# Two-layer relational graph convolution with a residual and row normalization

A Trainium2 kernel in Tile, and a series of changes to it. Each change is traced through the code, then its result is given.

Edges are taken in tiles of 128; gpsimd gathers source rows by indirect DMA, VectorE builds weighted one-hot matrices in `hots`, and TensorE multiplies the two to sum messages per destination window in PSUM. Layer 1 also sums the layer-2 messages whose sources are already finished, so `layer_2` handles the plain bunches, then the regrouped remaining edges, and adds each bunch's window from a PSUM bank into `acc2`. Deferred work sits in `Later` lists (`jobs`, `todo`, `between`), which run callbacks once the tile count `i` reaches their time, in the order in which they were queued. For each block of nodes `finish` transposes the sums (`turned_rows`), adds the residual and takes statistics (`measured`), then normalizes and stores to `out` (`scaled`). Tile derives every semaphore from program order and accesses, while rotating buffers such as `banks` and `os_` are chosen by `next_of`; a flag computed on the chip accompanies a slower general path.

## The inputs

The reference program's inputs, by name, type and shape:

~~~text
x: float32 [12500, 128]
src: int32 [200000]
dst: int32 [200000]
edge_attr_42: float32 [200000, 42]
edge_weight: float32 [200000]
node_vec: float32 [12500]
L0_gnn_w_rel1: float32 [10, 128, 128]
L0_gnn_root1: float32 [128, 128]
L0_gnn_b1: float32 [128]
L0_gnn_w_rel2: float32 [10, 128, 128]
L0_gnn_root2: float32 [128, 128]
L0_gnn_b2: float32 [128]
~~~

## The kernel

This version passes the check below. Parts that the changes do not touch are left out, as marked.

~~~python
from contextlib import ExitStack
import concourse.bass as bass
import concourse.tile as tile
from concourse import bass_isa, mybir
from concourse.bass import ds
from concourse.masks import make_identity
from concourse._compat import with_exitstack
F32 = mybir.dt.float32
BF16 = mybir.dt.bfloat16
I32 = mybir.dt.int32
AF = mybir.ActivationFunctionType
ALU = mybir.AluOpType
AX = mybir.AxisListType
PSUM = bass.MemoryType.PSUM
DRAM = bass.MemoryType.DRAM
DVE = mybir.EngineType.DVE
SP = mybir.EngineType.SP
P = 128
NREL = 10
EMB = 16
RS = 32
WN = 12
KW = NREL * WN
WMAX = 120
GROUPS = ((4, 38.6), (2, 20.8))
G = 16
QB = 4
GB = 6
OB = 7
GQ = 8
GB2 = 8
AHEAD = 1
BEHIND = 2
LAND = 2
DB = 8
Q = 32
L = 40
CT = 128
YB = 512
RN = 2 * YB
RT = 11
REACH = 560
SIGMAS = 4.25
BN = 2 * P
KSEEN = (3, 43)
KGAP = 44
HB = 4
SPLIT = 64
LEAD = 40
RUSH = 32
LAST = 40
READY = 5
NEAR = 4
GAPW = 112
LOW = 1 << 13
TOPN = (1 << 14) - 1
OFF = 80
EDGE = 2 * OFF + WN
RW = RN + EDGE
W = 128
GT = 125
EPS = 1e-5
FAR = 1 << 20
@with_exitstack
def rgcn_resnorm_kernel(ctx: ExitStack, tc: tile.TileContext, x, src, dst, attr, w_rel1, root1, b1,
                        w_rel2, root2, b2, out):
    nc = tc.nc
    N, C = x.shape
    E = src.shape[0]
    D = attr.shape[1]
    CE = CT * P
    NT = -(-E // P)
    NCH = -(-NT // CT)
    parts = [(t, min(QB, NT - t)) for t in range(0, NT, QB)]
    NPT = len(parts)
    CP = CT // QB
    NPAD = N + W
# ... lines 78 to 81 left out
    NBLK = len(starts)
    ranges = [[(a, b - a) for a, b in zip(starts, starts[1:] + [N])]]
    def done_after(k):
        if k == NBLK - 1:
            return NT
        f = starts[k + 1] / N
        t = int((E * f + 5 * (E * f * (1 - f)) ** 0.5) / P) + 2
        if t >= NT:
            return NT
        return min(a + n for a, n in parts if a + n >= t)
    HALF = NT * P - E
    STEP = P * N // E
# ... lines 94 to 98 left out
    def finished_in(k):
        return -(-done_after(k) // QB) - 1 + BEHIND
    K0, K1 = KSEEN
    seen_from = {k: QB * (finished_in(k) + READY) for k in range(K0, K1 + 1)}
    NR = min(P - 1, 1 + (NT - seen_from[K0]) // RT)
    T0 = NT - RT * NR
    NX = T0 + RT
    ER = RT * P
    assert NR < P and 0 < T0 and NX <= 2 * CT and ER < 2048 and 2048 * LOW <= 1 << 24
    assert all(seen_from[k] < seen_from[k + 1] and starts[k + 2] - starts[k + 1] == BN for k in range(K0, K1))
    def limit_of(t):
        return starts[max((k for k in seen_from if seen_from[k] <= t), default=K0) + 1] if t >= NX else starts[KGAP + 1]
# ... lines 111 to 114 left out
    def extents(a, b, base):
        to, at = [], base
        for r in range(a, b):
            m, d = sum(mean[a:r]), (SIGMAS ** 2 * sum(var[a:r])) ** 0.5
            e, g = sum(mean[a:r + 1]), (SIGMAS ** 2 * sum(var[a:r + 1])) ** 0.5
            to.append((max(base, int(base + m - d) - 1), int(base + e + g) + 3))
        return to
    def row_width(r):
        return int(max(11.6 / dense[t] for t in range(r * RT, r * RT + RT)) + 1.99) if r else GAPW
    def rows_at(u, at):
        rs = [r for r, (lo, hi) in at.items() if lo < u * P + P and hi > u * P]
        return (min(rs), max(rs)) if rs else (max(at), max(at))
    def nodes_at(u, at):
        a, b = rows_at(u, at)
        return STEP * (T0 + RT * a) - OFF, min(N - 1, STEP * (T0 + RT * (b + 1)) + OFF + WN)
    sections, slots, extent = [], 0, [{}, {}]
    for l, (a, last) in enumerate(((0, SPLIT), (SPLIT, NR))):
# ... lines 132 to 144 left out
        if not l:
            UX = slots // P
    NT2 = slots // P
    def floor_of(t):
        return starts[sum(done_after(k) <= t for k in range(NBLK - 1))]
    def bounds(t):
        return max(0, t * STEP - OFF, floor_of(t)), min(N - 1, t * STEP + OFF)
    def bounds2(u):
        return nodes_at(u, extent[u >= UX])
    def width2(u):
        a, b = rows_at(u, extent[u >= UX])
        w = max(row_width(r) for r in range(a, b + 1))
        assert w <= WMAX
        return w
    def group_at(u, end):
        for n, m in GROUPS:
            if u % P + n <= P and u + n <= end:
# ... lines 162 to 173 left out
    const = ctx.enter_context(tc.tile_pool(name="const", bufs=1))
    dram = ctx.enter_context(tc.tile_pool(name="dram", bufs=1, space=DRAM))
    fin = ctx.enter_context(tc.tile_pool(name="fin", bufs=1))
    small = ctx.enter_context(tc.tile_pool(name="small", bufs=2))
    ps_f = ctx.enter_context(tc.tile_pool(name="ps_f", bufs=2, space=PSUM))
    hD = dram.tile([N, C], F32, name="hD")
    hT = dram.tile([C, N], F32, name="hT")
    XH = dram.tile([2 * N, 2 * C], F32, name="XH")
    YD = dram.tile([(N + 1) * NREL, C], F32, name="YD")
    by_node = YD.rearrange("(n r) c -> n (r c)", r=NREL)
    SD = dram.tile([C, NREL, N], F32, name="SD")
    KD = dram.tile([1, L + NT * P + L], F32, name="KD")
    CN = dram.tile([1, NT * P], F32, name="CN")
    counts = dram.tile([RS, NPAD], F32, name="counts")
    fast = ctx.enter_context(ExitStack())
    keep = fast.enter_context(tc.tile_pool(name="keep", bufs=1))
    rows_ = fast.enter_context(tc.tile_pool(name="rows", bufs=2))
    lasting = fast.enter_context(tc.tile_pool(name="lasting", bufs=1))
    gathers = [lasting.tile([P, GQ * C], F32, name=f"g{i}") for i in range(GB)]
    hots_ = [lasting.tile([P, YB], F32, name=f"oh{i}") for i in range(OB)]
    staged = [lasting.tile([P, HB * C], F32, name=f"ys{i}") for i in range(2)]
    turn_of_ = {"g": 0, "oh": 0, "ys": 0}
    def next_of(kind, of):
        turn_of_[kind] += 1
        return of[(turn_of_[kind] - 1) % len(of)]
    first_layer = ExitStack()
    ps_z = first_layer.enter_context(tc.tile_pool(name="ps_z", bufs=1, space=PSUM))
    ps_c = first_layer.enter_context(tc.tile_pool(name="ps_c", bufs=1, space=PSUM))
    prep = first_layer.enter_context(tc.tile_pool(name="prep", bufs=1))
    eqp = first_layer.enter_context(tc.tile_pool(name="eqp", bufs=2))
    ident = const.tile([P, P], F32, name="ident")
    make_identity(nc, ident)
    idxE = keep.tile([P, NT], I32, name="idxE")
    keyE = keep.tile([P, NT], F32, name="keyE")
    wE = keep.tile([P, NT], F32, name="wE")
    moved = keep.tile([P, 2 * G], I32, name="moved")
    movedf = keep.tile([P, 2 * G], F32, name="movedf")
    cc = keep.tile([P, 2, NREL, RW], F32, name="cc")
    def chunk_rows(c):
        return min(CT, NT - c * CT)
# ... lines 214 to 223 left out
    def early(c, ins):
        if c < 1:
            tc.keep_in_program_order(ins)
            if first_index:
                tc.add_manual_dep(ins.ins, first_index.ins.name, behind, reason="the first gather waits for it")
        return ins
    def later(ins):
        for f in ahead:
            tc.add_manual_dep(ins.ins, f.ins.name, behind, reason="the first counts wait for it")
    def turned(t, c, shift=0):
        t0 = max(0, c * CT - shift)
        p = c * CT + chunk_rows(c) - t0
        p = min(p, CT - shift if c == 0 else CT) if c < NCH - 1 else p
        pt = ps_f.tile([P, YB], F32, name="pf")
        nc.tensor.transpose(pt[:, :p], t[:p], ident[:p, :p])
        return pt, t0, p
    def to_edges(to, at, c):
        pt, t0, p = at
        return early(c, nc.vector.tensor_copy(to[:, t0:t0 + p], pt[:, :p]))
    def sources_in(c):
        p = chunk_rows(c)
        s_i = prep.tile([P, P], I32, name="s_i")
        rows_from(s_i, src, c, 0, P)
        return s_i
    def sources_turned(c, s_i):
        p = chunk_rows(c)
        s_f = prep.tile([P, P], F32, name="s_f")
        early(c, nc.vector.tensor_copy(s_f[:p], s_i[:p]))
        return turned(s_f, c)
    def sources(c):
        return to_edges(idxE, sources_turned(c, sources_in(c)), c)
    ahead = []
    first_index = sources(0)
    columns = const.tile([P, W], F32, name="columns")
# ... lines 258 to 260 left out
    pads = const.tile([P, L + 1], I32, name="pads")
    nc.gpsimd.iota(pads, pattern=[[1, L + 1]], base=FAR, channel_multiplier=0)
    lane = const.tile([P, P], F32, name="lane")
    nc.gpsimd.iota(lane, pattern=[[1, P]], base=0, channel_multiplier=P,
                   allow_small_or_imprecise_dtypes=True)
    even = keep.tile([NCH, CT], F32, name="even")
    nc.gpsimd.iota(even, pattern=[[STEP, CT]], base=0, channel_multiplier=STEP * CT,
                   allow_small_or_imprecise_dtypes=True)
    place = const.tile([P, 1], F32, name="place")
    nc.gpsimd.iota(place, pattern=[[0, 1]], base=0, channel_multiplier=1, allow_small_or_imprecise_dtypes=True)
    low = const.tile([P, 1], F32, name="low")
    nc.gpsimd.iota(low, pattern=[[0, 1]], base=16 * (STEP * T0 - OFF), channel_multiplier=16 * STEP * RT,
                   allow_small_or_imprecise_dtypes=True)
    riota = const.tile([P, NREL], F32, name="riota")
    nc.vector.tensor_scalar(riota, iota[:, :NREL], -1.0, float(NREL), op0=ALU.mult, op1=ALU.add)
    bank = ps_c.tile([P, YB], F32, name="bank")
    at = [0]
    def in_bank(n):
        at[0] += n
        assert at[0] <= YB
        return bank[:, at[0] - n:at[0]]
# ... lines 282 to 284 left out
    identb = const.tile([P, P], BF16, name="identb")
    nc.vector.tensor_copy(identb, ident)
    eps = const.tile([P, 1], F32, name="eps")
    nc.vector.memset(eps, EPS)
    own = const.tile([P, P], F32, name="own")
# ... lines 290 to 293 left out
    fl = const.tile([P, 1], F32, name="fl")
    nc.vector.memset(fl, 0.0)
    negs = const.tile([1, HALF], F32, name="negs")
# ... lines 297 to 299 left out
    flag_i = const.tile([1, 1], I32, name="flag_i")
    b_i = keep.tile([NCH, CT], I32, name="b_i")
    b_r = keep.tile([NCH, CT], I32, name="b_r")
# ... lines 303 to 307 left out
    def places():
        off = keep.tile([NCH, CT], F32, name="off")
        early(0, nc.vector.tensor_tensor(off, b_i, even, op=ALU.subtract))
        b_f = keep.tile([NCH, CT], F32, name="b_f")
        lows = keep.tile([NCH, CT], F32, name="lows")
# ... lines 313 to 330 left out
        lap_of = keep.tile([NCH, CT], I32, name="lap_of")
# ... lines 332 to 337 left out
        worst = keep.tile([NCH, 1], F32, name="worst")
        nc.vector.tensor_reduce(worst, off, axis=AX.X, op=ALU.max)
        nc.vector.tensor_tensor(fl[:NCH], fl[:NCH], worst, op=ALU.max)
    limit = keep.tile([P, RT], F32, name="limit")
    rooms = keep.tile([P, 2], F32, name="rooms")
    some = keep.tile([P, 1], F32, name="some")
    def more(to, r, by):
        nc.vector.tensor_scalar(some, place, r - 0.5, float(by), op0=ALU.is_gt, op1=ALU.mult)
        nc.vector.tensor_tensor(to, to, some, op=ALU.add)
    def row_limits():
        tiles = keep.tile([P, RT], F32, name="tiles")
# ... lines 349 to 367 left out
    def shifted_rows(a, b, limit):
        nc.vector.tensor_scalar(moved[:, :b - a], idxE[:, a:b], limit - 0.5, float(N), op0=ALU.is_lt, op1=ALU.mult)
        nc.vector.tensor_tensor(idxE[:, a:b], idxE[:, a:b], moved[:, :b - a], op=ALU.add)
# ... lines 371 to 384 left out
    reach_of = [keep.tile([P, NC2], F32, name=f"reach{i}") for i in range(2)]
    first_of = keep.tile([P, 1], F32, name="first_of")
    high = keep.tile([P, 1], F32, name="high")
    def tile_limits():
        u = keep.tile([P, NC2], F32, name="u")
# ... lines 390 to 413 left out
    def weights_in():
        for l, (wr, ro, bi) in enumerate(((w_rel1, root1, b1), (w_rel2, root2, b2))):
            t = const.tile([P, NREL, C], F32, name=f"w{l}")
            later(nc.sync.dma_start(t, wr.rearrange("r d o -> d r o")))
            wsb.append(t)
            t = const.tile([P, C], F32, name=f"root{l}")
            later(nc.sync.dma_start(t, ro))
            rsb.append(t)
            t = const.tile([P, 1], F32, name=f"b{l}")
            later(nc.sync.dma_start(t, bi.rearrange("(c o) -> c o", o=1)))
            bsb.append(t)
    def argmax(c, ty, v, p, n, pool, ri, top):
        early(c, nc.vector.tensor_reduce(top[:p], v, axis=AX.X, op=ALU.max))
        eq = pool.tile([P, n, NREL], F32, name="eq")
# ... lines 428 to 431 left out
    def attributes_in(c, q):
        p = chunk_rows(c)
        n = p - 1 if c == NCH - 1 else p
        m = prep.tile([P, Q * D], F32, name=f"m{q % 2}")
# ... lines 436 to 441 left out
    def types_in(c):
        p = chunk_rows(c)
        last = c == NCH - 1
        d_i = prep.tile([P, P + L + 1], I32, name="d_i")
# ... lines 446 to 452 left out
        return d_i, prep.tile([P, P], F32, name="ty"), [attributes_in(c, q) for q in range(2)]
    def types_part(c, got, q):
        p = chunk_rows(c)
        argmax(c, got[1][:p, q * Q:(q + 1) * Q], got[2][q][:p].rearrange("p (j d) -> p j d", d=D)[:, :, EMB:EMB + NREL],
               p, Q, prep, riotaP, topP[q % 2])
        if q + 2 < P // Q:
            got[2].append(attributes_in(c, q + 2))
    def types_out(c, got):
# ... lines 461 to 464 left out
        d_f = prep.tile([P, P + L + 1], F32, name="d_f")
        early(c, nc.vector.tensor_copy(d_f[:p], d_i[:p]))
        k = prep.tile([P, P], F32, name="k")
# ... lines 468 to 473 left out
    def keys_turned(c, got, d_f):
        p = chunk_rows(c)
        key = prep.tile([P, P], F32, name="key")
        nc.vector.tensor_scalar(key[:p], d_f[:p, :P], d_f[:p, 0:1], None, op0=ALU.subtract)
        nc.vector.scalar_tensor_tensor(key[:p], got[1][:p], float(WN), key[:p], op0=ALU.mult, op1=ALU.add)
        return turned(key, c)
    def checked(c, d_f):
        p = chunk_rows(c)
        bad = prep.tile([P, P], F32, name="bad")
        far = prep.tile([P, P], F32, name="far")
# ... lines 484 to 486 left out
        f = prep.tile([P, 2], F32, name="f")
# ... lines 488 to 492 left out
    def window_of(c):
        t0 = max(0, c * CT - 1)
        p = min(NT, (c + 1) * CT - 1) - t0 if c < NCH - 1 else NT - t0
        return t0, p, p - 1 if c == NCH - 1 else p
    def keys_in(c):
        t0, p, n = window_of(c)
        kh = prep.tile([P, P + 2 * L], F32, name="kh")
# ... lines 500 to 505 left out
    def same(c, kh, d):
        p = window_of(c)[1]
        R = P + L
        if d == 1:
            nc.vector.tensor_copy(kpP[:p], kh[:p])
        eq = eqp.tile([P, DB, R], BF16, name="eqb")
# ... lines 512 to 514 left out
    def summed_up(c, eq, d, pc):
        p = window_of(c)[1]
        R = P + L
        if d == 1:
            pc = ps_f.tile([P, 4, P], F32, name="pf")
# ... lines 520 to 524 left out
    def weights_turned(c, held):
        t0, p, n = window_of(c)
        pc = held.pop()
        cn = prep.tile([P, P], F32, name="cn")
        wp = prep.tile([P, P], F32, name="wp")
# ... lines 530 to 539 left out
    def weights_out(c, at):
        to_edges(wE, at, c)
    def prepared(c):
# ... lines 543 to 577 left out
        weights_out(c, at)
    def block(k):
        n0, n = ranges[-1][k]
        return n0, n, [(t, min(P, n - t * P)) for t in range(-(-n // P))]
    def rows_dma(sb, dr, k, store):
        n0, n, _ = block(k)
        full = n // P
        pairs = []
        if full:
            pairs.append((sb[:, :full], dr[n0:n0 + full * P, :].rearrange("(t p) c -> p t c", p=P)))
        if n % P:
            pairs.append((sb[:n % P, full], dr[n0 + full * P:n0 + n, :]))
        for a, b in pairs:
            nc.sync.dma_start(b, a) if store else nc.sync.dma_start(a, b)
    zero = const.tile([P, YB], F32, name="zero")
    home = [prep]
    hbs = {}
    def rows_in(k):
        if home[0] is prep:
            if k == NBLK - 1:
                xb = fin.tile([P, 1, C], F32, name="xbe")
            else:
                hbs[k] = prep.tile([P, 2, 2 * C], F32, name=f"hb{k % 2}")
                xb = hbs[k][:, :, :C]
        else:
            xb = home[0].tile([P, 3, C], F32, name="xb")
        rows_dma(xb, x, k, False)
        return xb
    def features_in(k, l, xb):
        n0, n, subs = block(k)
        last = "e" if k == len(ranges[-1]) - 1 else ""
        fT = fin.tile([P, (len(subs) if last else 3) * P], F32, name="fT" + last)
# ... lines 610 to 612 left out
        pt = ps_f.tile([P, YB], F32, name="pf")
# ... lines 614 to 617 left out
    def summed(fT, k, l):
        n0, n, subs = block(k)
        po = ps_f.tile([P, YB], F32, name="pf")
        nc.tensor.matmul(po[:, :n], rsb[l], fT[:, :n], start=True, stop=False)
        nc.tensor.matmul(po[:, :n], ident, acc[:, n0:n0 + n], start=False, stop=True)
        return shifted(po, k, l)
    def shifted(po, k, l):
        n = block(k)[1]
        tail = {NBLK - 1: "e", NBLK - 2: "d"}.get(k, "")
        a = fin.tile([P, P if tail else 3 * P], F32, name="a" + tail)
        nc.scalar.activation(a[:, :n], po[:, :n], AF.Identity if l else AF.Relu, bias=bsb[l])
        return a
    def block_rows(a, k, l):
        n0, n, subs = block(k)
        pr = ps_f.tile([P, 4, C], F32, name="pf")
        for t, h in subs:
            nc.tensor.transpose(pr[:h, t, :], a[:, t * P:t * P + h], ident)
        if not l:
            nc.sync.dma_start(hT[:, n0:n0 + n], a[:, :n])
            hb = home[0].tile([P, 2, C], F32, name="hb")
# ... lines 638 to 641 left out
    def spans(k):
        n = block(k)[1]
        return [(p, slice(a, b)) for p, a, b in ((P, 0, n // P), (n % P, n // P, -(-n // P))) if p and b > a]
    def normed(k, xb, pr, held=None):
        v = held[0] if held else home[0].tile([P, 3, C], F32, name="v")
        mv = small.tile([P, 4, 2], F32, name="mv")
        rstd = small.tile([P, 4], F32, name="rstd")
# ... lines 649 to 651 left out
        for t, h in subs:
            st = small.tile([P, nc.vector.BN_STATS_DIM], F32, name="st")
# ... lines 654 to 658 left out
        o = held[1] if held else home[0].tile([P, 3, C], F32, name="o")
# ... lines 660 to 663 left out
    HELD = "clamped to a node on the chip"
    def cleared(l, k, h):
        n0, n, _ = block(k)
        o = n0 % RN
        H = NREL // 2
        nc.scalar.activation(cc[:, l, h * H:(h + 1) * H, o:o + n], zero[:, None, :n].to_broadcast([P, H, n]), AF.Copy)
    def sums_stored(k):
        n0, n, _ = block(k)
        o = n0 % RN
        nc.sync.dma_start(SD[:, :, n0:n0 + n], cc[:, 1, :, o:o + n])
    def has_sums(k):
        return starts[k + 1] > bounds(NX)[0] if k + 1 < NBLK else True
    first_sum = starts[min(k for k in range(NBLK) if has_sums(k))]
    def lap_of_tile(t):
        return max(0, t * STEP - OFF) // RN
    def lap_begun(ls):
        nc.scalar.activation(cc[:, ls, :, :EDGE], cc[:, ls, :, RN:], AF.Copy)
    def edge_cleared(ls):
        nc.vector.memset(cc[:, ls, :, RN:], 0.0)
    def projected(k, l, sums, w=None, f=None, po=None):
        n = block(k)[1]
        if po is None:
            po = ps_f.tile([P, YB], F32, name="pf")
# ... lines 687 to 691 left out
    def gathered(g, j, table, idx, n):
        nc.gpsimd.indirect_dma_start(out=g[:, j * C:(j + n) * C], out_offset=None, in_=table,
                                     in_offset=bass.IndirectOffsetOnAxis(ap=idx, axis=0))
    def hots(keys, weights, cols, n, m):
        oh = next_of("oh", hots_)
        for j in range(n):
            nc.vector.tensor_scalar(oh[:, j * m:(j + 1) * m], cols[:, :m], keys[:, j:j + 1], weights[:, j:j + 1],
                                    op0=ALU.is_equal, op1=ALU.mult)
        return oh
    def offsets(row, t0, n, limits, ring=True):
        lims = [limits(t0 + j) for j in range(n)]
        if ring:
# ... lines 704 to 709 left out
        return [nc.s_assert_within(v, a, b, skip_runtime_bounds_check_because="clamped to these nodes on the chip")
                for v, (a, b) in zip(vals, lims)]
    def sum_into(ls, zp, at, off, w):
        m = NREL * w
        if ls.stop - ls.start == 2:
# ... lines 715 to 720 left out
    class Later:
        def __init__(self):
            self.due = []
        def at(self, t, f):
            self.due.append((t, f))
        def run(self, t):
            while True:
                now = [d for d in self.due if d[0] <= t]
                if not now:
                    return
                for d in now:
                    self.due.remove(d)
                    d[1](t)
        def job(self, t, g, unit):
            def step(t):
                wait = next(g, None)
                if wait is not None:
                    self.at(t + wait * unit, step)
            self.at(t, step)
    ALL, ONE, TWO = slice(0, 2), slice(0, 1), slice(1, 2)
    END = 1 << 30
# ... lines 742 to 750 left out
    def layer_1():
# ... lines 752 to 755 left out
        def finish(k, t):
# ... lines 757 to 762 left out
            v = u // 2
            o = block(k)[0] % RN
            po = [projected(k, 0, cc[:, 0, :, o:o + block(k)[1]], rsb[0], fTs[k])]
            both = has_sums(k)
            reused = starts[k] + RN < N
            assert not reused or t + 7 * u <= (starts[k] + RN - OFF - WN) // STEP
            fin_a[k] = shifted(po.pop(), k, 0)
            def projected_rows(b, h, r):
                kept_rows()
                m = min(HB, NREL - r) * C
                yb = yb_ if u else next_of("zp", fixed)
                nc.tensor.matmul(yb[:h, :m], fin_a[k][:, b * P:b * P + h], wsb[1][:, r:r + m // C, :], start=True, stop=True)
                unkept.append(lambda: projected_kept(yb, b, h, r))
            def projected_kept(yb, b, h, r):
                ys = next_of("ys", staged)
                m = min(HB, NREL - r) * C
                nc.scalar.activation(ys[:h, :m], yb[:h, :m], AF.Copy)
# ... lines 780 to 783 left out
            def rows_out(_):
                a = fin_a[k]
                pr = ps_f.tile([P, 4, C], F32, name="pf")
                n0, n, subs = block(k)
                for i, h in subs:
                    nc.tensor.transpose(pr[:h, i, :], a[:, i * P:i * P + h], ident)
                po.append(pr)
            def rows_kept(_):
                pr = po.pop()
                hb = hbs.pop(k)
                for p, s in spans(k):
                    nc.scalar.activation(hb[:p, s, C:], pr[:p, s], AF.Copy)
                rows_dma(hb, XH[N:], k, True)
            def features_kept(_):
                n0, n, _ = block(k)
                nc.sync.dma_start(hT[:, n0:n0 + n], fin_a[k][:, :n])
# ... lines 800 to 822 left out
            if k + 1 < NBLK - 1:
                def fetch(t):
                    xbs[k + 1] = rows_in(k + 1)
                def turn(t):
                    n0, n, subs = block(k + 1)
                    pt = ps_f.tile([P, YB], F32, name="pf")
                    for i, h in subs:
                        nc.tensor.transpose(pt[:, i * P:i * P + h], xbs[k + 1][:h, i, :], ident[:h, :h])
                    po.append(pt)
                def turned_kept(t):
                    n0, n, subs = block(k + 1)
                    pt = po.pop()
                    fTs[k + 1] = fin.tile([P, 3 * P], F32, name="fT")
                    nc.scalar.activation(fTs[k + 1][:, :n], pt[:, :n], AF.Copy)
                todo.at(t + u, fetch)
                w = 2 if k == NBLK - 3 else 5
                todo.at(t + w * u, turn)
                todo.at(t + (w + 1) * u, turned_kept)
        unkept = []
        def kept_rows(_=None):
            if unkept:
                unkept.pop()()
        fin_a = {}
        yb_ = ps_z.tile([P, YB], F32, name="yb")
        xbs[0] = rows_in(0)
        fTs[0] = features_in(0, 0, xbs[0])
        jobs = Later()
# ... lines 850 to 864 left out
            def wipe(t, a=a):
                m = min(YB, NREL * RW - a)
                nc.scalar.activation(cc[:, 1].rearrange("p r n -> p (r n)")[:, a:a + m], zero[:, :m], AF.Copy)
# ... lines 868 to 870 left out
        fixed = [ps_z.tile([P, YB], F32, name=f"zp{i}") for i in range(4)]
        for p in range(-AHEAD, NPT + BEHIND):
# ... lines 873 to 907 left out
            def sums(a, b, then=None):
# ... lines 909 to 913 left out
                if not a and t0 % CT == 0:
                    row = rows_.tile([1, CT], I32, name="row")
# ... lines 916 to 978 left out
    comp = fast.enter_context(tc.tile_pool(name="comp", bufs=1))
    home[0] = comp
    ps_y = fast.enter_context(tc.tile_pool(name="ps_y", bufs=1, space=PSUM))
    banks = [ps_y.tile([P, YB], F32, name=f"zy{i}") for i in range(3)]
    turn_of_["zp"] = 0
    masking = ExitStack()
    ps_m = masking.enter_context(tc.tile_pool(name="ps_m", bufs=1, space=PSUM))
    idxB = comp.tile([P, NT2], I32, name="idxB")
    keyB = comp.tile([P, NT2], F32, name="keyB")
    wB = comp.tile([P, NT2], F32, name="wB")
    rowB = comp.tile([1, NT2], I32, name="rowB")
    mask = ps_m.tile([P, 3 * YB], I32, name="go")
# ... lines 991 to 993 left out
    FIRST = 2 * NREL * RW - N - W
    acc2 = every[:, FIRST:]
    packed = comp.tile([P, -(-NT2 // P), 2 * P], F32, name="packed")
    edge = STEP * (T0 + RT * SPLIT)
    def brought_together(ready, first):
        EW = P + ER
# ... lines 1000 to 1004 left out
        A, X, Y, K, S, V = (spans_[n] for n in "AXYKSV")
        Z = comp.tile([P, P], F32, name="Z")[:NR]
# ... lines 1007 to 1019 left out
        tri = comp.tile([P, P], F32, name="tri")
# ... lines 1021 to 1037 left out
        for a in range(0, RT, 4):
            pt = ps_f.tile([P, YB], F32, name="pf")
# ... lines 1040 to 1058 left out
        f = comp.tile([P, 4], F32, name="fB")
# ... lines 1060 to 1065 left out
        po = ps_f.tile([P, YB], F32, name="pf")
# ... lines 1067 to 1073 left out
        start = comp.tile([P, 4], I32, name="start")
# ... lines 1075 to 1119 left out
        def put(i, c):
# ... lines 1121 to 1131 left out
            pp = ps_f.tile([P, YB], F32, name="pf")
# ... lines 1133 to 1148 left out
    def listed(c):
# ... lines 1150 to 1152 left out
        li = comp.tile([P, P], I32, name="li")
        s_f = comp.tile([P, P], F32, name="bs_f")
        nc.vector.tensor_copy(li[:p], la[:p])
        si = comp.tile([P, P], I32, name="si")
        ki = comp.tile([P, P], I32, name="ki")
        dn = comp.tile([P, P], F32, name="dn")
# ... lines 1159 to 1164 left out
        ps = ps_f.tile([P, YB], F32, name="pf")
        nc.tensor.transpose(ps[:, :p], s_f[:p], ident[:p, :p])
        nc.vector.tensor_scalar(si[:p], ki[:p], 4, None, op0=ALU.arith_shift_right)
        b = comp.tile([P, 4], F32, name="bB")
        key = comp.tile([P, P], F32, name="keyb")
        firsts, lasts = key[0:1], dn[0:1]
        def by_tile(to, vals):
            nc.vector.memset(to, float(vals[0]))
            for i in range(1, p):
                if vals[i] != vals[i - 1]:
                    nc.vector.tensor_scalar(b[:, 3:4], place, i - 0.5, float(vals[i] - vals[i - 1]), op0=ALU.is_gt, op1=ALU.mult)
                    nc.vector.tensor_tensor(to, to, b[:, 3:4], op=ALU.add)
# ... lines 1177 to 1202 left out
        pk = ps_f.tile([P, YB], F32, name="pf")
        nc.tensor.transpose(pk[:, :p], key[:p], ident[:p, :p])
        v = comp.tile([P, P], F32, name="vB")
# ... lines 1206 to 1212 left out
        w = comp.tile([P, P], F32, name="tri")
# ... lines 1214 to 1218 left out
        pw = ps_f.tile([P, YB], F32, name="pf")
# ... lines 1220 to 1223 left out
    def flagged():
        pf = ps_f.tile([P, YB], F32, name="pf")
        nc.tensor.transpose(pf[0:1, :P], fl, ident)
        flag_f = const.tile([1, 1], F32, name="flag_f")
        nc.vector.tensor_reduce(flag_f, pf[0:1, :P], axis=AX.X, op=ALU.max)
        nc.vector.tensor_copy(flag_i, flag_f)
    def layer_2():
        def units(a, b):
            return [(True, u, n, w) for u, n, w in groups2 if a <= u < b]
# ... lines 1233 to 1256 left out
        NB = len(bunches)
# ... lines 1258 to 1260 left out
        NG = issued[-1]
        def reach(b):
            second, t0, n, w = b
            r = [(bounds2 if second else bounds)(t) for t in range(t0, t0 + n)]
            return min(lo for lo, _ in r), max(hi for _, hi in r) + w
        reaches = [reach(b) for b in bunches]
        TOGETHER = 8
        bank_of, cols, tiles = [], YB, 0
        for p, (second, _, n, w) in enumerate(bunches):
            m = w if second else n * w
            if cols + m > YB or tiles + n > TOGETHER or p in (plain - 3, plain) or p >= NB - 4:
                bank_of.append((bank_of[-1][0] + 1 if bank_of else 0, 0))
                cols, tiles = m, n
            else:
                bank_of.append((bank_of[-1][0], cols))
                cols, tiles = cols + m, tiles + n
        cuts = list(range(0, N, BN)) + [a for a in range(0, N, P) if abs(a - edge) < BN]
        cuts = sorted(set(cuts))
        ranges.append([(a, b - a) for a, b in zip(cuts, cuts[1:] + [N])])
        NB2 = len(cuts)
        touching = [[p for p, (lo, hi) in enumerate(reaches) if lo < a + n and hi > a] for a, n in ranges[-1]]
        done_at = [1 + max(t) for t in touching]
        first_at = [min(t) for t in touching]
        AH, BE = 3, 2
        todo, jobs, between = Later(), Later(), Later()
        finals = sorted(range(NB2), key=lambda k: (done_at[k], k))
        heavy = [k for k in finals if block(k)[0] + block(k)[1] > first_sum]
        opening = issued[plain - AH]
        due_at = [issued[max(0, first_at[k] - AH - 2)] for k in range(NB2)]
        for j, k in enumerate(heavy):
            due_at[k] = min(due_at[k], opening + 12 * j - 12)
        begin = sorted(range(NB2), key=lambda k: (due_at[k], k))
        xs = [comp.tile([P, 2, C], F32, name=f"x{i}") for i in range(3)]
        vs = [every[:, FIRST - 4 * BN:FIRST - 3 * BN].rearrange("p (t c) -> p t c", c=C)]
        os_ = [comp.tile([P, 2, C], F32, name=f"o{i}") for i in range(2)]
# ... lines 1296 to 1300 left out
        def features_in_turn(j):
            if j < NB2:
                k = begin[j]
                n0, n, _ = block(k)
                fTs[k] = next_of("h", hs)
                nc.sync.dma_start(fTs[k][:, :n], hT[:, n0:n0 + n])
        def begun(j):
            k = begin[j]
            n0, n, _ = block(k)
            po = ps_f.tile([P, YB], F32, name="pf")
            nc.tensor.matmul(po[:, :n], rsb[1], fTs.pop(k)[:, :n], start=True, stop=True)
            nc.scalar.activation(acc2[:, n0:n0 + n], po[:, :n], AF.Identity, bias=bsb[1])
            features_in_turn(j + 3)
        def rows_in_turn(j):
            if j < NB2:
                xbs[finals[j]] = xs[j % len(xs)]
                rows_dma(xbs[finals[j]], x, finals[j], False)
        def seen_in(j):
            if j < len(heavy):
                k = heavy[j]
                n0, n, _ = block(k)
                sds[k] = next_of("sd", held)
                nc.sync.dma_start(sds[k][:, :, :n], SD[:, :, n0:n0 + n])
        def seen(j, i):
            k = heavy[j]
            n0, n, _ = block(k)
            po = alone[j % 2]
            def one(r):
                nc.tensor.matmul(po[:, :n], wsb[1][:, r, :], sds[k][:, r, :n], start=(r == 0), stop=(r == NREL - 1))
                if r == NREL - 1:
                    sds.pop(k)
                    seen_in(j + 2)
            def added(_):
                assert k in begin[:begins]
                nc.vector.tensor_tensor(acc2[:, n0:n0 + n], acc2[:, n0:n0 + n], po[:, :n], op=ALU.add)
                whole.add(k)
            for r in range(NREL):
                between.at(i + 2 * r // 3, lambda _, r=r: one(r))
            between.at(i + 20, added)
        free_from, unscaled = [0], []
        def finish(j, i):
            k = finals[j]
            n0, n, subs = block(k)
            assert k in whole or k not in heavy
            held = {}
            def turned_rows(i):
                held["pr"] = pr = ps_f.tile([P, 4, C], F32, name="pf")
                for b, h in subs:
                    nc.tensor.transpose(pr[:h, b, :], acc2[:, n0 + b * P:n0 + b * P + h], ident)
                del pr
                if jobs.due or i >= NG - RUSH:
                    measured(i)
                else:
                    todo.at(i + 9, measured)
            def measured(i):
                while unscaled:
                    unscaled[0](i)
                pr, xb = held.pop("pr"), xbs.pop(k)
                held["v"] = v = next_of("v", vs)
                held["mv"] = mv = small.tile([P, 4, 2], F32, name="mv")
                held["rstd"] = rstd = small.tile([P, 4], F32, name="rstd")
                for p, s in spans(k):
                    nc.vector.tensor_tensor(v[:p, s], pr[:p, s], xb[:p, s], op=ALU.add)
                for b, h in subs:
                    st = small.tile([P, nc.vector.BN_STATS_DIM], F32, name="st")
                    nc.vector.bn_stats(st[:h], v[:h, b, :])
                    nc.vector.bn_aggr(mv[:h, b, :], st[:h])
                for p, s in spans(k):
                    nc.scalar.activation(rstd[:p, s], mv[:p, s, 1], AF.Sqrt, bias=eps[:p])
                rows_in_turn(j + 3)
                unscaled.append(scaled)
                if i < NG - RUSH:
                    todo.at(i + 4, scaled)
                else:
                    scaled(i)
            def scaled(_):
                if scaled not in unscaled:
                    return
                unscaled.remove(scaled)
                v, mv, rstd = (held.pop(a) for a in ("v", "mv", "rstd"))
                o = next_of("o", os_)
                for p, s in spans(k):
                    nc.vector.reciprocal(rstd[:p, s], rstd[:p, s])
                for b, h in subs:
                    nc.vector.tensor_scalar(o[:h, b, :], v[:h, b, :], mv[:h, b, 0:1], rstd[:h, b:b + 1],
                                            op0=ALU.subtract, op1=ALU.mult)
                rows_dma(o, out, k, True)
            if i >= NG - RUSH:
                todo.run(END)
                turned_rows(i)
            else:
                at = max(i + 8, free_from[0])
                free_from[0] = at + 11
                todo.at(at, turned_rows)
        rowP = comp.tile([1, 2 * CT], I32, name="rowP")
        for c in range(2):
# ... lines 1397 to 1402 left out
        def flag_loaded():
            return nc.values_load_multi_w_load_instructions(
                flag_i[0:1, 0:1], min_val=0, max_val=1, skip_runtime_bounds_check_because=HELD)[1][0]
# ... lines 1406 to 1414 left out
        for p in range(-AH, NB + BE):
            if p == plain - AH:
                assert wanted[0] in ready
                masking.close()
                ps_n = fast.enter_context(tc.tile_pool(name="ps_n", bufs=1, space=PSUM))
                banks[:] = [next_of("zp", banks) for _ in banks] + [ps_n.tile([P, YB], F32, name="zq")]
                turn_of_["zp"] = 0
                alone += [ps_n.tile([P, YB], F32, name=f"alone{j}") for j in range(2)]
                for j in range(len(heavy)):
                    seen(j, i + 6 + 12 * j)
            if p + AH < NB:
                second, t0, n, w = bunches[p + AH]
                keys, weights = (keyB, wB) if second else (keyE, wE)
                assert not second or {t0 // P, (t0 + n - 1) // P} <= ready
                ohs[p + AH] = hots(keys[:, t0:t0 + n], weights[:, t0:t0 + n], columns, n, w)
            if p == -AH:
# ... lines 1431 to 1436 left out
            if p < NB:
                second, t0, n, w = bunches[p]
                oh = ohs.pop(p)
                zp, col = zps[p] = (next_of("zp", banks) if not bank_of[p][1] else zps[p - 1][0]), bank_of[p][1]
                for j in range(n):
                    if made % GQ == 0:
                        g = next_of("g", gathers)
                        turn = used_[id(g)] = 1 - used_.get(id(g), 1)
                    at = GQ - 1 - made % GQ if turn else made % GQ
                    made += 1
                    t = t0 + j
# ... lines 1448 to 1452 left out
                for j in range(n):
                    g, at = gs.pop(j)
                    o = col if second else col + j * w
                    nc.tensor.matmul(zp[:, o:o + w], g[:, at * C:(at + 1) * C], oh[:, j * w:(j + 1) * w],
                                     start=not second or j == 0, stop=not second or j == n - 1)
                    between.run(issued[p] + j + 1)
                i = issued[p + 1]
            if flag is None and i >= NG - 28 * QB:
                assert not jobs.due
                flagged()
                flag = i
            elif flag is not None and not flag_value and i >= flag + 20 * QB:
                flag_value.append(flag_loaded())
            jobs.run(i)
            if opened is None and wanted[0] in ready:
                opened = i
                for j in range(2):
                    seen_in(j)
            if p >= NB - 4:
                due = [q for q in sorted(zps) if q < p]
            else:
                due = [q for q in sorted(zps) if bank_of[q][0] <= bank_of[p][0] - 2]
                if p >= plain:
                    due = due[:max(2, sum(bank_of[q][0] <= bank_of[p][0] - 3 for q in due))]
            for q in due:
                second, t0, n, w = bunches[q]
                zp, col = zps.pop(q)
                for j in range(1 if second else n):
                    t = t0 + j
                    if (second, t) not in offs:
                        if second:
                            m = min(GB2, (UX if t < UX else NT2) - t)
                            assert {t // P, (t + m - 1) // P} <= ready
                            vals = offsets(rowB[:, t:t + m], t, m, bounds2, False)
                        else:
                            m = min(GB2, (NX if t >= T0 else T0) - t)
                            vals = offsets(rowP[:, t:t + m], t, m, bounds, False)
                        offs = {k: v for k, v in offs.items() if k[0] and (k[1] >= UX) != (t >= UX)}
                        offs.update({(second, t + d): v for d, v in enumerate(vals)})
                    s = acc2[:, ds(offs[second, t], w)]
                    nc.vector.tensor_tensor(s, s, zp[:, col + j * w:col + (j + 1) * w], op=ALU.add)
            todo.run(i)
            summed_to = min(zps, default=min(p + 1, NB))
            while ended < NB2 and done_at[finals[ended]] <= summed_to and (finals[ended] in whole or finals[ended] not in heavy):
                finish(ended, i)
                ended += 1
        assert not jobs.due and not todo.due and not between.due and ended == NB2
        return flag_value[0]
    flag = layer_2()
    in_order.close()
    fast.close()
    gp = ctx.enter_context(tc.tile_pool(name="gp", bufs=2))
    ga = ctx.enter_context(tc.tile_pool(name="ga", bufs=1))
    home[0] = ga
    gps = ctx.enter_context(tc.tile_pool(name="gps", bufs=1, space=PSUM))
    acc = ga.tile([P, NPAD], F32, name="acc")
    def window(b0, k):
        return nc.s_assert_within(b0 + k * W, 0, N - 1, skip_runtime_bounds_check_because=(
            "a tile's last window starts at or before its greatest node"))
    def relations(ty, dt):
        o = gp.tile([P, RS], dt, name="rel" + ("b" if dt == BF16 else "f"))
        nc.vector.tensor_scalar(o, iota[:, :RS], ty, None, op0=ALU.is_equal)
        return o
    def each_tile(before, stages):
        with tc.For_i(0, E, GT) as e:
            d_i = gp.tile([P, 1], I32, name="gd_i")
            nc.sync.dma_start(d_i[:GT], dst[ds(e, GT)].rearrange("(e o) -> e o", o=1))
            a = gp.tile([P, 1, D], F32, name="ga")
            nc.sync.dma_start(a[:GT, 0], attr[ds(e, GT), :])
            ty = gp.tile([P, 1], F32, name="gty")
            nc.vector.memset(ty, 0.0)
            argmax(2, ty[:GT], a[:GT, :, EMB:EMB + NREL], GT, 1, gp, riota,
                   gp.tile([P, 1], F32, name="gtop"))
            d = gp.tile([P, 1], F32, name="gd")
            mx = gp.tile([P, 2], F32, name="gmx")
# ... lines 1528 to 1532 left out
            gm = gp.tile([P, 2], F32, name="gm")
            nc.gpsimd.partition_all_reduce(gm, mx, P, bass_isa.ReduceOp.max)
            base = gp.tile([P, 1], F32, name="gbase")
            nc.vector.tensor_scalar(base, gm[:, 1:2], -1.0, 0.0, op0=ALU.mult, op1=ALU.max)
            nc.vector.tensor_scalar(base, base, float(N - 1), None, op0=ALU.min)
            bw = gp.tile([P, 2], I32, name="gbw")
            nc.vector.tensor_copy(bw[:, 0:1], base)
            nc.vector.tensor_tensor(d, d, base, op=ALU.subtract)
            span = gp.tile([P, 1], F32, name="gspan")
# ... lines 1542 to 1550 left out
            for body, after in stages:
                dw = gp.tile([P, 1], F32, name="gdw")
# ... lines 1553 to 1558 left out
    def g_count(d, rel, off):
        oh = gp.tile([P, W], BF16, name="gohb")
        nc.vector.tensor_scalar(oh, iota, d, None, op0=ALU.is_equal)
        pc = gps.tile([P, W], F32, name="gpc")
        nc.tensor.matmul(pc[:RS], rel, oh, start=True, stop=True)
        nc.vector.tensor_tensor(acc[:RS, ds(off, W)], acc[:RS, ds(off, W)], pc[:RS], op=ALU.add)
    def g_before(table):
        def before(e, ty):
            rel = relations(ty, F32)
            pt = gps.tile([P, P], F32, name="gpt")
            nc.tensor.transpose(pt[:RS], rel, ident)
            relT = gp.tile([RS, P], F32, name="grelT")
            nc.scalar.activation(relT, pt[:RS], AF.Copy)
            v = gp.tile([P, 1], F32, name="gv")
            nc.vector.memset(v, 0.0)
            s_i = gp.tile([P, 1], I32, name="gs_i")
            nc.sync.dma_start(s_i[:GT], src[ds(e, GT)].rearrange("(e o) -> e o", o=1))
            g = gp.tile([P, C], F32, name="gg")
# ... lines 1577 to 1581 left out
    def g_look(d, st, off):
        relT, v = st[:2]
        cw = gp.tile([RS, W], F32, name="gcw")
        nc.sync.dma_start(cw, counts[:, ds(off, W)])
        pl = gps.tile([P, W], F32, name="gpl")
        nc.tensor.matmul(pl, relT, cw, start=True, stop=True)
        junk = gp.tile([P, W], F32, name="gjunk")
        part = gp.tile([P, 1], F32, name="gpart")
        nc.vector.scalar_tensor_tensor(junk, iota, d, pl, op0=ALU.is_equal, op1=ALU.mult, accum_out=part)
        nc.vector.tensor_tensor(v, v, part, op=ALU.add)
    def g_messages(l):
        def messages(st):
# ... lines 1594 to 1596 left out
            pm = gps.tile([P, C], F32, name="gpm")
            for r in range(NREL):
                vr = gp.tile([P, 1], F32, name="gvr")
                nc.vector.tensor_scalar(vr, ty, float(r), v, op0=ALU.is_equal, op1=ALU.mult)
                gr = gp.tile([P, C], F32, name="ggr")
                nc.vector.tensor_scalar(gr, g, vr, None, op0=ALU.mult)
                pt = gps.tile([P, P], F32, name="gpt")
                nc.tensor.transpose(pt, gr, ident)
                gT = gp.tile([P, P], F32, name="ggT")
                nc.scalar.activation(gT, pt, AF.Copy)
                nc.tensor.matmul(pm, gT, wsb[l][:, r, :], start=(r == 0), stop=(r == NREL - 1))
            ms = gp.tile([P, C], F32, name="gms")
# ... lines 1609 to 1611 left out
    def g_add(d, ms, off):
        oh = gp.tile([P, W], F32, name="gohf")
        nc.vector.tensor_scalar(oh, iota, d, None, op0=ALU.is_equal)
        pc = gps.tile([P, W], F32, name="gpc")
        nc.tensor.matmul(pc, ms, oh, start=True, stop=True)
        nc.vector.tensor_tensor(acc[:, ds(off, W)], acc[:, ds(off, W)], pc, op=ALU.add)
# ... lines 1618 to 1630 left out
_INS = ["x", "src", "dst", "edge_attr_42", "L0_gnn_w_rel1", "L0_gnn_root1", "L0_gnn_b1", "L0_gnn_w_rel2",
        "L0_gnn_root2", "L0_gnn_b2"]
def kernel(**inputs):
# ... lines 1634 to 1640 left out
    for name in _INS:
        a = _np.ascontiguousarray(inputs[name])
        arrays[f"in_{name}_dram"] = a
        args.append(nc.dram_tensor(f"in_{name}_dram", a.shape, _mybir.dt.from_np(a.dtype), kind="ExternalInput").ap())
    shape = _np.shape(inputs["x"])
    args.append(nc.dram_tensor("out_0_dram", shape, _mybir.dt.float32, kind="ExternalOutput").ap())
# ... lines 1647 to 1651 left out
~~~

## The check

Each version is built for the chip and then run in the instruction-level simulator with its race detector on. The run must end, and the outputs must be finite and agree with the reference within bounds. A version can fail by a data race (a PSUM bank conflict among them), a semaphore race, a deadlock, NaN or inf, wrong values, a read of memory that it has not written, or a refusal by the build. The simulator fills memory that was never written with NaN and refuses most reads of bytes that still belong to an earlier tile. Tile gives a tile its slot at its first write; tiles of one tag take their slots in the order in which the code first writes them, while other ready work may be reordered; a deadlock over slots is found when the kernel is built.

## Change 1, to the kernel above

This one passes the check and is taken as given; a later change starts from it.

~~~diff
--- before.py
+++ after.py
@@ -1313,7 +1313,7 @@
             features_in_turn(j + 3)
         def rows_in_turn(j):
             if j < NB2:
-                xbs[finals[j]] = xs[j % len(xs)]
+                xbs[finals[j]] = next_of("x", xs)
                 rows_dma(xbs[finals[j]], x, finals[j], False)
         def seen_in(j):
             if j < len(heavy):
@@ -1324,7 +1324,7 @@
         def seen(j, i):
             k = heavy[j]
             n0, n, _ = block(k)
-            po = alone[j % 2]
+            po = alone[0]
             def one(r):
                 nc.tensor.matmul(po[:, :n], wsb[1][:, r, :], sds[k][:, r, :n], start=(r == 0), stop=(r == NREL - 1))
                 if r == NREL - 1:
@@ -1335,9 +1335,9 @@
                 nc.vector.tensor_tensor(acc2[:, n0:n0 + n], acc2[:, n0:n0 + n], po[:, :n], op=ALU.add)
                 whole.add(k)
             for r in range(NREL):
-                between.at(i + 2 * r // 3, lambda _, r=r: one(r))
-            between.at(i + 20, added)
-        free_from, unscaled = [0], []
+                between.at(i + r // 2, lambda _, r=r: one(r))
+            between.at(i + 10, added)
+        free_from = [0]
         def finish(j, i):
             k = finals[j]
             n0, n, subs = block(k)
@@ -1351,10 +1351,8 @@
                 if jobs.due or i >= NG - RUSH:
                     measured(i)
                 else:
-                    todo.at(i + 9, measured)
+                    todo.at(i + 6, measured)
             def measured(i):
-                while unscaled:
-                    unscaled[0](i)
                 pr, xb = held.pop("pr"), xbs.pop(k)
                 held["v"] = v = next_of("v", vs)
                 held["mv"] = mv = small.tile([P, 4, 2], F32, name="mv")
@@ -1368,15 +1366,11 @@
                 for p, s in spans(k):
                     nc.scalar.activation(rstd[:p, s], mv[:p, s, 1], AF.Sqrt, bias=eps[:p])
                 rows_in_turn(j + 3)
-                unscaled.append(scaled)
                 if i < NG - RUSH:
                     todo.at(i + 4, scaled)
                 else:
                     scaled(i)
             def scaled(_):
-                if scaled not in unscaled:
-                    return
-                unscaled.remove(scaled)
                 v, mv, rstd = (held.pop(a) for a in ("v", "mv", "rstd"))
                 o = next_of("o", os_)
                 for p, s in spans(k):
@@ -1390,7 +1384,7 @@
                 turned_rows(i)
             else:
                 at = max(i + 8, free_from[0])
-                free_from[0] = at + 11
+                free_from[0] = at + 9
                 todo.at(at, turned_rows)
         rowP = comp.tile([1, 2 * CT], I32, name="rowP")
         for c in range(2):
@@ -1417,9 +1411,9 @@
                 assert wanted[0] in ready
                 masking.close()
                 ps_n = fast.enter_context(tc.tile_pool(name="ps_n", bufs=1, space=PSUM))
-                banks[:] = [next_of("zp", banks) for _ in banks] + [ps_n.tile([P, YB], F32, name="zq")]
+                banks[:] = [next_of("zp", banks) for _ in banks] + [ps_n.tile([P, YB], F32, name=f"zq{j}") for j in range(2)]
                 turn_of_["zp"] = 0
-                alone += [ps_n.tile([P, YB], F32, name=f"alone{j}") for j in range(2)]
+                alone.append(ps_n.tile([P, YB], F32, name="alone"))
                 for j in range(len(heavy)):
                     seen(j, i + 6 + 12 * j)
             if p + AH < NB:
@@ -1437,7 +1431,7 @@
             if p < NB:
                 second, t0, n, w = bunches[p]
                 oh = ohs.pop(p)
-                zp, col = zps[p] = (next_of("zp", banks) if not bank_of[p][1] else zps[p - 1][0]), bank_of[p][1]
+                zps[p] = zp = next_of("zp", banks)
                 for j in range(n):
                     if made % GQ == 0:
                         g = next_of("g", gathers)
@@ -1452,7 +1446,7 @@
                     gs[j] = g, at
                 for j in range(n):
                     g, at = gs.pop(j)
-                    o = col if second else col + j * w
+                    o = 0 if second else j * w
                     nc.tensor.matmul(zp[:, o:o + w], g[:, at * C:(at + 1) * C], oh[:, j * w:(j + 1) * w],
                                      start=not second or j == 0, stop=not second or j == n - 1)
                     between.run(issued[p] + j + 1)
@@ -1468,15 +1462,8 @@
                 opened = i
                 for j in range(2):
                     seen_in(j)
-            if p >= NB - 4:
-                due = [q for q in sorted(zps) if q < p]
-            else:
-                due = [q for q in sorted(zps) if bank_of[q][0] <= bank_of[p][0] - 2]
-                if p >= plain:
-                    due = due[:max(2, sum(bank_of[q][0] <= bank_of[p][0] - 3 for q in due))]
-            for q in due:
+            for q in [q for q in sorted(zps) if q <= p - (1 if p >= NB - 4 else BE)]:
                 second, t0, n, w = bunches[q]
-                zp, col = zps.pop(q)
                 for j in range(1 if second else n):
                     t = t0 + j
                     if (second, t) not in offs:
@@ -1490,7 +1477,8 @@
                         offs = {k: v for k, v in offs.items() if k[0] and (k[1] >= UX) != (t >= UX)}
                         offs.update({(second, t + d): v for d, v in enumerate(vals)})
                     s = acc2[:, ds(offs[second, t], w)]
-                    nc.vector.tensor_tensor(s, s, zp[:, col + j * w:col + (j + 1) * w], op=ALU.add)
+                    nc.vector.tensor_tensor(s, s, zps[q][:, j * w:(j + 1) * w], op=ALU.add)
+                del zps[q]
             todo.run(i)
             summed_to = min(zps, default=min(p + 1, NB))
             while ended < NB2 and done_at[finals[ended]] <= summed_to and (finals[ended] in whole or finals[ended] not in heavy):
~~~

## Change 2, on top of change 1

~~~diff
--- before.py
+++ after.py
@@ -49,7 +49,7 @@
 LEAD = 40
 RUSH = 32
 LAST = 40
-READY = 5
+READY = 7
 NEAR = 4
 GAPW = 112
 LOW = 1 << 13
@@ -201,7 +201,8 @@
     ps_c = first_layer.enter_context(tc.tile_pool(name="ps_c", bufs=1, space=PSUM))
     prep = first_layer.enter_context(tc.tile_pool(name="prep", bufs=1))
     eqp = first_layer.enter_context(tc.tile_pool(name="eqp", bufs=2))
-    ident = const.tile([P, P], F32, name="ident")
+    w1_ident = const.tile([P, NREL + 1, C], F32, name="w1")
+    ident = w1_ident[:, NREL, :]
     make_identity(nc, ident)
     idxE = keep.tile([P, NT], I32, name="idxE")
     keyE = keep.tile([P, NT], F32, name="keyE")
@@ -413,7 +414,7 @@
     wsb, rsb, bsb = [], [], []
     def weights_in():
         for l, (wr, ro, bi) in enumerate(((w_rel1, root1, b1), (w_rel2, root2, b2))):
-            t = const.tile([P, NREL, C], F32, name=f"w{l}")
+            t = w1_ident[:, :NREL, :] if l else const.tile([P, NREL, C], F32, name="w0")
             later(nc.sync.dma_start(t, wr.rearrange("r d o -> d r o")))
             wsb.append(t)
             t = const.tile([P, C], F32, name=f"root{l}")
@@ -767,6 +768,9 @@
             reused = starts[k] + RN < N
             assert not reused or t + 7 * u <= (starts[k] + RN - OFF - WN) // STEP
             fin_a[k] = shifted(po.pop(), k, 0)
+            if u and k <= K1:
+                spread(k, t, both, reused)
+                return
             def projected_rows(b, h, r):
                 kept_rows()
                 m = min(HB, NREL - r) * C
@@ -838,6 +842,55 @@
                 w = 2 if k == NBLK - 3 else 5
                 todo.at(t + w * u, turn)
                 todo.at(t + (w + 1) * u, turned_kept)
+        def spread(k, t, both, reused):
+            n0, n, subs = block(k)
+            assert n == BN and len(subs) == 2 and k + 1 < NBLK - 1
+            held = {}
+            def sums_out():
+                if both:
+                    sums_stored(k)
+                xbs[k + 1] = rows_in(k + 1)
+            def unit(b, r):
+                a = fin_a[k][:, b * P:(b + 1) * P]
+                end = r + HB if r + HB < NREL else NREL + 1
+                held[b, r] = yb = yb_ if b != (r > HB) else ps_f.tile([P, YB], F32, name="pf")
+                nc.tensor.matmul(yb[:, :(end - r) * C], a, w1_ident[:, r:end, :], start=True, stop=True)
+            def unit_out(b, r):
+                yb = held.pop((b, r))
+                m = min(HB, NREL - r) * C
+                if r + HB >= NREL:
+                    nc.scalar.activation(hbs[k][:, b, C:], yb[:, m:m + C], AF.Copy)
+                ys = next_of("ys", staged)
+                nc.scalar.activation(ys[:, :m], yb[:, :m], AF.Copy)
+                row = n0 + 1 + b * P
+                nc.sync.dma_start(by_node[row:row + P, r * C:r * C + m], ys[:, :m])
+            def rows_out():
+                rows_dma(hbs.pop(k), XH[N:], k, True)
+                nc.sync.dma_start(hT[:, n0:n0 + n], fin_a[k][:, :n])
+            def turn():
+                for b, h in block(k + 1)[2]:
+                    nc.tensor.transpose(yb_[:, b * P:b * P + h], xbs[k + 1][:h, b, :], ident[:h, :h])
+            def turned():
+                m = block(k + 1)[1]
+                fTs[k + 1] = fin.tile([P, 3 * P], F32, name="fT")
+                nc.scalar.activation(fTs[k + 1][:, :m], yb_[:, :m], AF.Copy)
+            steps = [(4, sums_out), (6, lambda: unit(0, 8)), (8, lambda: unit_out(0, 8)),
+                     (8, lambda: unit(1, 8)), (10, lambda: unit_out(1, 8)), (10, rows_out)]
+            if reused:
+                steps += [(12, lambda: cleared(0, k, 0))]
+            steps += [(14, turn), (16, turned)]
+            if reused:
+                steps += [(16, lambda: cleared(0, k, 1))]
+            steps += [(18, lambda: unit(0, 0)), (20, lambda: unit_out(0, 0))]
+            if both and reused:
+                steps += [(20, lambda: cleared(1, k, 0))]
+            steps += [(22, lambda: unit(1, 0)), (24, lambda: unit_out(1, 0))]
+            if both and reused:
+                steps += [(24, lambda: cleared(1, k, 1))]
+            steps += [(26, lambda: unit(0, 4)), (28, lambda: unit_out(0, 4)),
+                      (30, lambda: unit(1, 4)), (32, lambda: unit_out(1, 4)), (32, lambda: fin_a.pop(k))]
+            for i, f in steps:
+                todo.at(t + i, lambda _, f=f: f())
         unkept = []
         def kept_rows(_=None):
             if unkept:
@@ -1264,16 +1317,6 @@
             r = [(bounds2 if second else bounds)(t) for t in range(t0, t0 + n)]
             return min(lo for lo, _ in r), max(hi for _, hi in r) + w
         reaches = [reach(b) for b in bunches]
-        TOGETHER = 8
-        bank_of, cols, tiles = [], YB, 0
-        for p, (second, _, n, w) in enumerate(bunches):
-            m = w if second else n * w
-            if cols + m > YB or tiles + n > TOGETHER or p in (plain - 3, plain) or p >= NB - 4:
-                bank_of.append((bank_of[-1][0] + 1 if bank_of else 0, 0))
-                cols, tiles = m, n
-            else:
-                bank_of.append((bank_of[-1][0], cols))
-                cols, tiles = cols + m, tiles + n
         cuts = list(range(0, N, BN)) + [a for a in range(0, N, P) if abs(a - edge) < BN]
         cuts = sorted(set(cuts))
         ranges.append([(a, b - a) for a, b in zip(cuts, cuts[1:] + [N])])
@@ -1281,7 +1324,7 @@
         touching = [[p for p, (lo, hi) in enumerate(reaches) if lo < a + n and hi > a] for a, n in ranges[-1]]
         done_at = [1 + max(t) for t in touching]
         first_at = [min(t) for t in touching]
-        AH, BE = 3, 2
+        AH, BE = 3, 3
         todo, jobs, between = Later(), Later(), Later()
         finals = sorted(range(NB2), key=lambda k: (done_at[k], k))
         heavy = [k for k in finals if block(k)[0] + block(k)[1] > first_sum]
@@ -1368,8 +1411,6 @@
                 rows_in_turn(j + 3)
                 if i < NG - RUSH:
                     todo.at(i + 4, scaled)
-                else:
-                    scaled(i)
             def scaled(_):
                 v, mv, rstd = (held.pop(a) for a in ("v", "mv", "rstd"))
                 o = next_of("o", os_)
@@ -1381,7 +1422,8 @@
                 rows_dma(o, out, k, True)
             if i >= NG - RUSH:
                 todo.run(END)
-                turned_rows(i)
+                for f in (turned_rows, scaled):
+                    f(i)
             else:
                 at = max(i + 8, free_from[0])
                 free_from[0] = at + 9
~~~

The change joins `ident` to the second layer's weights, adds `spread` for layer-1 blocks, raises `READY` and `BE`, deletes `bank_of`, and moves the late call of `scaled` into `finish`. Two things are to be checked: whether `next_of("zp", banks)` returns only banks whose sums are already added, and whether `scaled` runs for every block, including those drained by `todo.run(END)`.

`banks` holds `zy0` to `zy2` until `p == plain - AH`. Iteration p first issues bunch p's matmuls into `next_of("zp", banks)`, then adds the bunches with `q <= p - (1 if p >= NB - 4 else BE)`. With `BE` = 3, bunches p - 1, p - 2 and p - 3 are all pending when bunch p is issued, and a rotation of three hands p the bank of p - 3. Its `start=True` matmuls replace those sums, and the add for p - 3 reads p's. This fault leaves finite wrong sums.

In `measured` the remaining call is `todo.at(i + 4, scaled)` under `if i < NG - RUSH:`. `finish` calls `scaled` itself only for the block just given to it. A queued block has `turned_rows` at least 8 tiles ahead and, if that is still before the bound (`jobs` is asserted empty by then), `measured` 6 later, so one ended within 14 tiles of the bound meets `measured` past it; `todo.run(END)` passes 1 << 30. Its `scaled` is neither queued nor called.

Those rows of `out` are never stored and stay NaN, which settles the comparison before the finite errors count.

Verdict: it produces NaN or inf.

Result: the version produced NaN or inf.

~~~text
output 0 (12500, 128): relative error nan (under 2e-2 is asked for); farthest at (5888, 0): nan for 1.3286223411560059; 59904 of 1600000 elements are not finite
~~~

## Change 3, to the kernel above

~~~diff
--- before.py
+++ after.py
@@ -1437,7 +1437,7 @@
             if p < NB:
                 second, t0, n, w = bunches[p]
                 oh = ohs.pop(p)
-                zp, col = zps[p] = (next_of("zp", banks) if not bank_of[p][1] else zps[p - 1][0]), bank_of[p][1]
+                zps[p] = zp = next_of("zp", banks)
                 for j in range(n):
                     if made % GQ == 0:
                         g = next_of("g", gathers)
@@ -1452,7 +1452,7 @@
                     gs[j] = g, at
                 for j in range(n):
                     g, at = gs.pop(j)
-                    o = col if second else col + j * w
+                    o = 0 if second else j * w
                     nc.tensor.matmul(zp[:, o:o + w], g[:, at * C:(at + 1) * C], oh[:, j * w:(j + 1) * w],
                                      start=not second or j == 0, stop=not second or j == n - 1)
                     between.run(issued[p] + j + 1)
@@ -1468,15 +1468,8 @@
                 opened = i
                 for j in range(2):
                     seen_in(j)
-            if p >= NB - 4:
-                due = [q for q in sorted(zps) if q < p]
-            else:
-                due = [q for q in sorted(zps) if bank_of[q][0] <= bank_of[p][0] - 2]
-                if p >= plain:
-                    due = due[:max(2, sum(bank_of[q][0] <= bank_of[p][0] - 3 for q in due))]
-            for q in due:
+            for q in [q for q in sorted(zps) if q <= p - (1 if p >= NB - 4 else BE)]:
                 second, t0, n, w = bunches[q]
-                zp, col = zps.pop(q)
                 for j in range(1 if second else n):
                     t = t0 + j
                     if (second, t) not in offs:
@@ -1490,7 +1483,8 @@
                         offs = {k: v for k, v in offs.items() if k[0] and (k[1] >= UX) != (t >= UX)}
                         offs.update({(second, t + d): v for d, v in enumerate(vals)})
                     s = acc2[:, ds(offs[second, t], w)]
-                    nc.vector.tensor_tensor(s, s, zp[:, col + j * w:col + (j + 1) * w], op=ALU.add)
+                    nc.vector.tensor_tensor(s, s, zps[q][:, j * w:(j + 1) * w], op=ALU.add)
+                del zps[q]
             todo.run(i)
             summed_to = min(zps, default=min(p + 1, NB))
             while ended < NB2 and done_at[finals[ended]] <= summed_to and (finals[ended] in whole or finals[ended] not in heavy):
~~~

The change gives every bunch its own bank from column 0 and adds a bunch's sums `BE` bunches later, or one later near the end, instead of following `bank_of`. Two things are to be checked: whether every bank from `next_of("zp", banks)` has had its earlier sums added before matmuls rewrite it, and whether the adds read exactly the columns the matmuls wrote.

Iteration p - 1 adds every bunch with `q <= p - 1 - BE`, that is up to p - 3, because `BE` is 2. When bunch p calls `next_of("zp", banks)`, only p - 1 and p - 2 are pending, and they occupy two of three banks; the third was last used by p - 3, whose add is earlier in the program, so Tile orders the matmul after that read. At `p == plain - AH` the list becomes the same three banks, oldest first, then `zq`. Bunches p, p + 1 and p + 2 then take the banks of p - 3, p - 2 and p - 1, each added one iteration before. Four banks follow. From `NB - 4` on, the lag is 1, which only adds sooner.

A plain bunch writes tile j at `o = j * w`, and its add reads `j * w:(j + 1) * w` for every j. A second-phase bunch accumulates its n tiles in columns 0 to w, and one add reads j = 0. Each plain `start=True` clears the bank's written bits, not its data, as the Trainium skill's PSUM page states, so neighbouring columns keep their sums. `summed_to` still follows `min(zps)`.

Verdict: it passes the check.

Result: the version passed the check.

## Change 4, to the kernel above

~~~diff
--- before.py
+++ after.py
@@ -1452,7 +1452,7 @@
                     gs[j] = g, at
                 for j in range(n):
                     g, at = gs.pop(j)
-                    o = col if second else col + j * w
+                    o = 0 if second else j * w
                     nc.tensor.matmul(zp[:, o:o + w], g[:, at * C:(at + 1) * C], oh[:, j * w:(j + 1) * w],
                                      start=not second or j == 0, stop=not second or j == n - 1)
                     between.run(issued[p] + j + 1)
~~~

The change makes each bunch's matmuls write from column 0 of `zp` rather than from `col`, while `bank_of` and the adds into `acc2` stay as they are. Two things are to be checked: whether the columns of `zp` that the adds read are those the bunch's matmuls wrote, and whether bunches sharing a bank leave one another's sums intact until added.

`bank_of` lets a bunch join its predecessor's bank while the columns stay within `YB` = 512 and the tiles within `TOGETHER` = 8, except at `plain - 3`, at `plain` and in the last four; its `col` is then the width already taken. The adds read `zp[:, col + j * w:col + (j + 1) * w]`, but the matmuls now write from column 0. Two bunches of m0 and m1 columns in a fresh bank write max(m0, m1) columns, while the second is read from m0 to m0 + m1, so its last columns were never written.

Layer 1 filled all eight PSUM banks: two `pf`, `yb`, four `zp` and `bank`. The three `zy` banks therefore lie on layer-1 tiles, and unwritten columns still belong to them. `zy0` is handed out first, over bytes that one of them held, and the add of its second bunch is refused. A chip would add stale numbers to `acc2`.

Sharing is broken too: the second bunch's `start=True` matmul at column 0 replaces its predecessor's sums, which wait until `bank_of` is two banks further. That would appear only in the final comparison, and the refused read stops the run earlier.

Verdict: it reads memory that it has not written, or goes out of bounds.

Result: the version read memory that it had not written, or went out of bounds.

~~~text
RuntimeError: Attempt to read data for psum tensor zy0_18804 (id: 208) accessed memory that's potentially conflicting with
  - yb_399 (line 846, id: 7)
~~~
